# A change to a kernel

A Trainium2 kernel in raw Bass. Each change is traced through the code before it is run; then its result is given, and at the end why.

## The inputs

The reference program's inputs, by name, type and shape:

~~~text
x: float32 [2048, 64]
adj: int32 [2048, 2048]
L0_gnn_W: float32 [64, 64]
L0_gnn_a: float32 [128, 1]
L1_gnn_w_k: float32 [64, 8]
L1_gnn_w_q: float32 [64, 8]
L2_gnn_W: float32 [64, 64]
L2_gnn_a: float32 [128, 1]
L3_gnn_W: float32 [64, 64]
L3_gnn_a: float32 [128, 1]
~~~

## The kernel

This version passes the check below. Parts that the changes do not touch are left out, as marked.

~~~python
from contextlib import ExitStack
import concourse.bass as bass
from concourse import mybir
ALU = mybir.AluOpType
ACT = mybir.ActivationFunctionType
F32 = mybir.dt.float32
BF16 = mybir.dt.bfloat16
F16 = mybir.dt.float16
F8 = mybir.dt.float8e4
U8 = mybir.dt.uint8
AX_X = mybir.AxisListType.X
def graph_layers(nc, x_in, adj_in, weights_in, out, slopes):
    PART = 128
    F = 64
    N = x_in.shape[1] // F * PART
    NT = N // PART
    GT = 4
    NG = NT // GT
    GW = GT * PART
    FV = F + 1
    E = 8
    NL = 3
    LW = 2 * F + 2
    STACK = 9 * E
    STACKM = STACK + 3
    SCORE_SCALE = 1.0 / float(E) ** 0.5
    LN_EPS = 1e-5
    LENGTH_BOUND = float(F) ** 0.5 * 1.001
    BEHIND = 3
    HALF = F * 2
    VP = 2 * FV
    PART_SCALE = 2.0 ** 12
    LN_PART_SCALE = 12 * 0.6931471805599453
    ROUNDING = 2.0 ** -8
    HIDE = 2.0 ** 40
    with ExitStack() as ctx:
        def sb(name, shape, dt):
            return ctx.enter_context(nc.sbuf_tensor(name, shape, dt))
        def sem(name):
            return ctx.enter_context(nc.semaphore(name))
# ... lines 41 to 45 left out
        wts = sb("wts", [F, NL * LW + 2 * E], F32)
# ... lines 47 to 56 left out
        xT = sb("xT", [PART, NG, GW], F32)
# ... lines 58 to 60 left out
        kT, qT = stackT[0:STACKM, 0], stackT[0:STACKM, 1]
        prob16 = prob[:, :, :, :].bitcast(F16).rearrange("p g t (a i) -> p g t a i", a=2)
        val16 = val[:, :, :, :].bitcast(F16)
# ... lines 64 to 77 left out
        stats = sb("stats", [PART, 2, GT, 6], F32)
        mv = sb("mv", [PART, 2, GT, 2], F32)
        v, rstd = (sb(n, [PART, 2, 2, GT], F32) for n in ("v", "rstd"))
        kq = sb("kq", [PART, 3, GT, 2 * E], F32)
        kq_part = sb("kq_part", [PART, 3, GT, 2 * E], BF16)
        k_stack = sb("k_stack", [PART, NT, STACKM], BF16)
        q_stack = y[:, :, :].bitcast(BF16)[:, :, 0:STACKM]
        mx = sb("mx", [PART, 3, NT], F32)
        psum = ctx.enter_context(nc.psum_tensor("psum", [PART, 8, 512], F32))
        TR, SRC, WH, MISC = 4, 5, 6, 7
        def acc(b):
            return psum[:, 2 + b % 2, 0:GT * FV].rearrange("p (t f) -> p t f", f=FV)
        def first_sums(q):
            return psum[:, q // 2, (q % 2) * VP:(q % 2) * VP + HALF + 1]
        def product_sums(k, q):
            return psum[:, k % 2, q * HALF:(q + 1) * HALF]
        def wh(b):
            return psum[:, b, 0:GT * (F + 2)].rearrange("p (t f) -> p t f", f=F + 2)
        def tiles(g):
            return slice(g * GT, (g + 1) * GT)
        def src_bank(k):
            return psum[:, (SRC, WH, TR, MISC)[k] if k < NG else SRC, :]
        def turn_bank(n):
            return psum[0:F, (TR, SRC, WH, MISC)[n] if n < NG else TR, :]
        SLOT = [0, 1, 0]
# ... lines 103 to 121 left out
        shift_ready = sem("shift_ready")
        tr_done = sem("tr_done")
        xT_ready = sem("xT_ready")
# ... lines 125 to 147 left out
        x_ready = sem("x_ready")
        hn_ready = sem("hn_ready")
        kq_done = sem("kq_done")
        kq_step = sem("kq_step")
        stacks_ready = sem("stacks_ready")
        stackT_done = sem("stackT_done")
        stackT_ready = sem("stackT_ready")
        parts_step = sem("parts_step")
# ... lines 156 to 166 left out
        mT_done = sem("mT_done")
        mT_ready = sem("mT_ready")
# ... lines 169 to 174 left out
        va_read = sem("va_read")
        rows_ready = sem("rows_ready")
        va_part = sem("va_part")
        va_ready = sem("va_ready")
        res_ready = sem("res_ready")
        def norm_at(layer, g):
            return layer * NG + g
        def turn_at(al, g):
            return {0: 0, "h": 1, 1: 2, 2: 3}[al] * NG + g
        LAYER = [0, 2, 3]
        TERM = [1.0, 0.5, 0.0, 1.0 / 6.0]
        block = ctx.enter_context(nc.Block())
        @block.sync
        def _(sp):
            sp.dma_start(x[:, :, :], x_in.rearrange("p (t f) -> p t f", f=F)).then_inc(x_loaded, 16)
            sp.dma_start(wts[:, :], weights_in).then_inc(w_loaded, 16)
            for g in range(NG):
                sp.wait_ge(x_ready, 3 * NG + g + 1)
                sp.dma_start(out[:, g * GT * F:(g + 1) * GT * F],
                             x[:, tiles(g), :].rearrange("p t f -> p (t f)")).then_inc(stored, 16)
            sp.wait_ge(stored, 16 * NG)
        def norm_pool(pool, layer, g):
            i = norm_at(layer, g)
            b = i % 2
            if layer == 0:
                pool.wait_ge(length_ready, 4 * (g + 1))
                pool.tensor_tensor(rstd[:, b], v[:, b], powers[:, 0:2, :], ALU.pow).then_inc(rstd_ready, 1)
            else:
                pool.wait_ge(mv_ready, i + 1)
                pool.tensor_scalar(v[:, b, 0, :], mv[:, b, :, 1], LN_EPS, None, ALU.add).then_inc(v_ready, 1)
                pool.wait_ge(v_ready, i + 1 - NG)
                pool.tensor_tensor(rstd[:, b, 0, :], v[:, b, 0, :], powers[:, 0, :], ALU.pow).then_inc(rstd_ready, 1)
        @block.gpsimd
        def _(pool):
            pool.memset(ident[:, :], 0.0).then_inc(zeroed, 1)
            for g in range(NG):
                for c in range(4):
                    pool.dma_start(adj[:, g, 4 * c:4 * c + 4, :],
                                   adj_in[g, :, 4 * c * GW:(4 * c + 4) * GW].rearrange("p (t i) -> p t i", i=GW),
                                   max_dma_last_dim=8192).then_inc(adj_loaded[4 * g + c], 16)
                    if g == 0 and c == 0:
                        pool.wait_ge(zeroed, 1)
                        pool.affine_select(out=ident[:, :], in_=ident[:, :], compare_op=ALU.not_equal, fill=1.0,
                                           base=0, pattern=[[-1, PART]], channel_multiplier=1).then_inc(ident_ready, 1)
            pool.wait_ge(wnorm_ready, 1)
            pool.tensor_tensor(w_norm2[:, 1:NL], w_norm[:, 1:NL], powers[:, 2, 0:NL - 1], ALU.pow).then_inc(wnorm_ready, 1)
            pool.wait_ge(wnorm_ready, 2)
            pool.tensor_scalar(shift[:, 1:NL, 0], w_norm2[:, 1:NL], LENGTH_BOUND, 1e-6, ALU.mult, ALU.add).then_inc(bound_ready, 1)
            for layer in range(4):
                for g in range(NG):
                    norm_pool(pool, layer, g)
        def turned_act(act, n, g):
            act.wait_ge(tr_done, n + 1)
            act.activation(xT[0:F, g, :], turn_bank(n), ACT.Copy).then_inc(xT_ready, 1)
        def weights_act(act, al, g):
            k = al * NG + g
            act.wait_ge(shift_ready, 3 * (al + 1))
            act.wait_ge(d_ready, k + 1)
            act.activation(b_col[:, al % 2, tiles(g)], d_col[:, tiles(g)], ACT.Exp, bias=shift[:, al, 2:3],
                           scale=1.0 - slopes[al]).then_inc(b_ready, 1)
            act.activation(val[:, SLOT[al], tiles(g), F], d_col[:, tiles(g)], ACT.Exp, bias=shift[:, al, 3:4],
                           scale=slopes[al]).then_inc(weight_ready, 1)
        def row_act(act, al, g):
            k = al * NG + g
            act.wait_ge(src_done, k + 1)
            act.activation(r_row[:, g, :], src_bank(k), ACT.Relu, bias=shift[:, al, 1:2],
                           scale=1.0 - slopes[al]).then_inc(relu_ready, 1)
            act.wait_ge(relu_ready, k + 1)
            act.activation(r_row[:, g, :], r_row[:, g, :], ACT.Exp, scale=-1.0).then_inc(r_ready, 1)
        def elu_act(act, al, g):
            k = al * NG + g
            act.wait_ge(h_ready, k + 1)
            act.activation(e[:, k % 2], h[:, k % 2], ACT.Relu, scale=-1.0).then_inc(neg_ready, 1)
            act.wait_ge(neg_ready, k + 1)
            act.activation(e[:, k % 2], e[:, k % 2], ACT.Exp, scale=-1.0).then_inc(e_ready, 1)
        def next_inputs_act(act, al, g):
            turned_act(act, turn_at(al, g), g)
            weights_act(act, al, g)
            row_act(act, al, g)
        def hide_act(act, g):
            act.wait_ge(p_ready, (g + 1) * NT)
            for c in range(4):
                t = slice(4 * c, 4 * c + 4)
                act.activation(hidden[:, g, t, :], adj[:, g, t, :], ACT.Copy, bias=-1.0, saturate=False).then_inc(hidden_ready, 1)
        def show_act(act, g):
            for c in range(4):
                t = slice(4 * c, 4 * c + 4)
                act.activation(adj[:, g, t, :], hidden[:, g, t, :], ACT.Copy, bias=1.0).then_inc(adj_back, 1)
        def sums_act(act, k):
            act.wait_ge(sums_done, k + 1)
            if k > 1:
                act.wait_ge(acc_done, k - 1)
            act.activation(sumsT[0:FV, k % 2, :], psum[0:FV, k % 2, :], ACT.Copy).then_inc(sumsT_ready, 1)
        def layer1_act(act):
            for g in range(NG):
                if g == NG - 1:
                    turned_act(act, turn_at("h", g), g)
                for which, dst in ((0, kT), (1, qT)):
                    act.wait_ge(stackT_done, 2 * g + which + 1)
                    act.activation(dst[0:STACKM, g, :], turned_stack(which), ACT.Copy).then_inc(stackT_ready, 1)
            for n in range(NT * 2):
                if not copied_by_act(n):
# ... lines 277 to 281 left out
                else:
                    to = max_stage[:, copies(n) % 2]
                    if copies(n) > 4:
                        act.wait_ge(rowmax_ready, nth_copied(copies(n) - 2) - 1)
                act.activation(to, max_pair(n), ACT.Copy).then_inc(max_copied, 1)
            for g in range(NG):
                act.wait_ge(mT_done, g + 1)
                act.activation(kT[0:STACKM, g, :], turned_stack(g % 2), ACT.Copy).then_inc(mT_ready, 1)
            for n in range(NG * NT // 2):
                act.wait_ge(scores_done, n + 1)
                if n > 2:
# ... lines 293 to 301 left out
        def max_pair(n):
            return psum[:, 2 * (n % 4):2 * (n % 4) + 2, :]
        def copied_by_act(n):
            return n % 4 != 3
        def copies(n):
            return n + 1 - (n + 1) // 4
        def nth_copied(i):
            return i - 1 + (i - 1) // 3
        def pair(n):
            return psum[:, 2 + 2 * (n % 3):4 + 2 * (n % 3), :]
        def attention(n):
            g, c = divmod(n, NT // 2)
            return prob16[:, g, 2 * c:2 * c + 2]
        def part_by_act(n):
            return n % 2 == 1
        def turned_stack(which):
            return psum[0:STACKM, [SRC, MISC][which], :].bitcast(BF16)[:, 0:GW]
        @block.scalar
        def _(act):
            act.wait_ge(consts_ready, 1)
            for g in range(NG):
                turned_act(act, turn_at(0, g), g)
            for g in range(NG):
                weights_act(act, 0, g)
            for g in range(NG):
                row_act(act, 0, g)
            for g in range(NG):
                sums_act(act, g)
                if g > 0:
                    turned_act(act, turn_at("h", g - 1), g - 1)
                elu_act(act, 0, g)
                if g < NG - 1:
                    hide_act(act, g)
            layer1_act(act)
            for al in range(1, NL):
                for g in range(NG):
                    sums_act(act, al * NG + g)
                    elu_act(act, al, g)
                    if al == 1:
                        next_inputs_act(act, 2, g)
        def block_dve(dve, al, g, jt):
            if jt == 0:
                dve.wait_ge(r_ready, al * NG + g + 1)
                if al > 0:
                    dve.wait_ge(adj_back, 4 * (g + 1))
                if al == 1:
                    dve.wait_ge(va_done, 3 * NG + g + 1)
                if al == 2:
                    dve.wait_ge(sums_done, NG + g + 1)
            if jt % GT == 0:
                dve.wait_ge(b_ready, al * NG + jt // GT + 1)
                if al == 0:
                    dve.wait_ge(adj_loaded[4 * g + jt // 4], 16)
            dve.scalar_tensor_tensor(out=prob[:, g, jt, :], in0=r_row[:, g, :], scalar=b_col[:, al % 2, jt:jt + 1],
                                     in1=adj[:, g, jt, :], op0=ALU.max, op1=ALU.mult).then_inc(p_ready, 1)
# ... lines 357 to 376 left out
        def layer_norm_dve(dve, layer, g, step):
            i = norm_at(layer, g)
            b = i % 2
            if step == 0:
                dve.wait_ge(y_ready, i + 1)
                for q in range(GT):
                    last = dve.bn_stats(stats[:, b, q, :], y[:, g * GT + q, :])
                last.then_inc(stats_ready, 1)
            if step == 1:
                dve.wait_ge(stats_ready, i + 1)
                for q in range(GT):
                    last = dve.bn_aggr(mv[:, b, q, :], stats[:, b, q, :])
                last.then_inc(mv_ready, 1)
                if layer == 0:
                    variance = mv[:, b, :, 1]
                    dve.wait_ge(mv_ready, i + 1)
                    dve.tensor_scalar(v[:, b, 0, :], variance, LN_EPS, None, ALU.add).then_inc(length_ready, 1)
                    dve.wait_ge(length_ready, 4 * g + 1)
                    dve.reciprocal(v[:, b, 1, :], v[:, b, 0, :]).then_inc(length_ready, 1)
                    dve.wait_ge(length_ready, 4 * g + 2)
                    dve.scalar_tensor_tensor(out=v[:, b, 1, :], in0=variance, scalar=float(F), in1=v[:, b, 1, :],
                                             op0=ALU.mult, op1=ALU.mult).then_inc(length_ready, 1)
                    dve.wait_ge(length_ready, 4 * g + 3)
                    dve.tensor_scalar(v[:, b, 1, :], v[:, b, 1, :], 1e-24, None, ALU.max).then_inc(length_ready, 1)
            if step == 2:
                dve.wait_ge(mv_ready, i + 1)
                dve.wait_ge(rstd_ready, i + 1)
                for q in range(GT):
                    last = dve.tensor_scalar(x[:, g * GT + q, :], y[:, g * GT + q, :], mv[:, b, q, 0:1],
                                             rstd[:, b, 0, q:q + 1], ALU.subtract, ALU.mult)
                last.then_inc(x_ready, 1)
        def unit_rows_dve(dve, g):
            dve.wait_ge(x_ready, g + 1)
            dve.tensor_tensor(y[:, tiles(g), :], x[:, tiles(g), :],
                              rstd[:, norm_at(0, g) % 2, 1, :].unsqueeze(2).to_broadcast([PART, GT, F]),
                              ALU.mult).then_inc(hn_ready, 1)
        def d_dve(dve, al, g):
            dve.wait_ge(wh_done, al * NG + g + 1)
            dve.tensor_copy(d_col[:, tiles(g)], wh(g if al == 0 else WH)[:, :, F + 1]).then_inc(d_ready, 1)
        def values_dve(dve, al, g):
            dve.wait_ge(weight_ready, al * NG + g + 1)
            v_g = val[:, SLOT[al], tiles(g), :]
            dve.tensor_tensor(v_g[:, :, 0:F], wh(g if al == 0 else WH)[:, :, 0:F],
                              v_g[:, :, F:F + 1].to_broadcast([PART, GT, F]), ALU.mult).then_inc(val_ready, 1)
        def split_rows_dve(dve, g):
            dve.wait_ge(hn_ready, g + 1)
            rows = y[:, tiles(g), :]
            v16 = val16[:, 1, tiles(g), :]
            dve.tensor_scalar(v16[:, :, 0:F], rows, PART_SCALE, None, ALU.mult).then_inc(parts_step, 1)
            dve.wait_ge(parts_step, 2 * g + 1)
            dve.scalar_tensor_tensor(out=v16[:, :, F:HALF], in0=rows, scalar=PART_SCALE, in1=v16[:, :, 0:F],
                                     op0=ALU.mult, op1=ALU.subtract).then_inc(parts_step, 1)
        def keys_dve(dve, g):
            src = psum[:, WH, 0:GT * 2 * E].rearrange("p (t f) -> p t f", f=2 * E)
            dve.wait_ge(kq_done, g + 1)
            n = 6 * g
            dve.tensor_copy(kq[:, 0], src).then_inc(kq_step, 1)
            for a in range(3):
                n += 1
                dve.wait_ge(kq_step, n)
                dve.tensor_copy(kq_part[:, a], kq[:, a]).then_inc(kq_step, 1)
                if a < 2:
                    n += 1
                    dve.wait_ge(kq_step, n)
                    dve.tensor_tensor(kq[:, a + 1], kq[:, a], kq_part[:, a], ALU.subtract).then_inc(kq_step, 1)
            dve.wait_ge(kq_step, n + 1)
            ks = k_stack[:, tiles(g), 0:STACK].rearrange("p t (a c e) -> p t a c e", a=3, c=3)
            qs = q_stack[:, tiles(g), 0:STACK].rearrange("p t (a c e) -> p t a c e", a=3, c=3)
            for a in range(3):
                dve.tensor_copy(ks[:, :, a, :, :], kq_part[:, a, :, 0:E].unsqueeze(2).to_broadcast([PART, GT, 3, E]))
                last = dve.tensor_copy(qs[:, :, :, a, :],
                                       kq_part[:, a, :, E:2 * E].unsqueeze(2).to_broadcast([PART, GT, 3, E]))
            last = dve.memset(q_stack[:, tiles(g), STACK:STACKM], 1.0)
            last.then_inc(stacks_ready, 1)
        BESIDE = {6: "elu0", 7: "elu1", 8: "elu2", 9: "elu3", 10: "norm0", 11: "norm1", 13: "norm2",
                  14: "unit", 15: "split", 19: "d", 20: "values", 22: "keys"}
        BESIDE_EARLY = {4: "elu0", 5: "elu1", 6: "elu2", 7: "elu3", 8: "norm0", 9: "norm1", 10: "norm2",
                        11: "d, values"}
        BESIDE_LAST = {1: "elu0", 2: "elu1", 3: "hide0, elu2", 4: "elu3", 5: "norm0", 7: "norm1", 8: "hide1",
                       9: "norm2", 10: "unit", 11: "hide2, split", 12: "hide3, keys"}
        def group_step_dve(dve, al, g, at):
            schedule = BESIDE if g < NG - 1 or al == 2 else BESIDE_LAST if al == 0 else BESIDE_EARLY
            for what in schedule.get(at, "").split(", "):
                step = int(what[-1]) if what[-1:].isdigit() else 0
                if what.startswith("elu"):
                    elu_dve(dve, al, g, step)
                if what.startswith("norm"):
                    layer_norm_dve(dve, LAYER[al], g, step)
                if what.startswith("hide"):
                    hide_dve(dve, step)
                if al == 0 and what == "unit":
                    unit_rows_dve(dve, g)
                if al == 0 and what == "split":
                    split_rows_dve(dve, g)
                if al == 0 and what == "keys":
                    keys_dve(dve, g)
                if al == 1 and what == "d":
                    d_dve(dve, 2, g)
                if al == 1 and what == "values":
                    values_dve(dve, 2, g)
        def hide_dve(dve, c):
            t = slice(4 * c, 4 * c + 4)
            dve.tensor_scalar(hidden[:, NG - 1, t, :], adj[:, NG - 1, t, :], -1.0, None, ALU.add,
                              saturate=False).then_inc(hidden_last, 1)
# ... lines 481 to 485 left out
                    if n >= (k + 1) * NT:
                        group_step_dve(dve, al, g, n - (k + 1) * NT)
        def product_dve(dve, n, g):
            k = n * NG + g
            b = k % 2
            rows = h[:, b]
            v16 = val16[:, n % 2, tiles(g), :]
            dve.wait_ge(va_done, k + 1)
            if n == 0:
                for c in range(2):
                    sums = psum[:, c, 0:2 * VP].rearrange("p (t f) -> p t f", f=VP)
                    dve.reciprocal(rinv[:, g * GT + 2 * c:g * GT + 2 * c + 2], sums[:, :, HALF])
                    last = dve.tensor_reduce(e[:, b, 2 * c:2 * c + 2, :], sums[:, :, 0:HALF].rearrange("p t (a f) -> p t f a", a=2),
                                             AX_X, ALU.add)
            else:
                last = dve.tensor_reduce(e[:, b], psum[:, b, :].rearrange("p (t a f) -> p t f a", t=GT, a=2), AX_X, ALU.add)
            last.then_inc(va_read, 1)
            dve.wait_ge(va_read, k + 1)
            dve.tensor_tensor(rows, e[:, b], rinv[:, tiles(g)].unsqueeze(2).to_broadcast([PART, GT, F]),
                              ALU.mult).then_inc(rows_ready, 1)
            dve.wait_ge(rows_ready, k + 1)
            if n < 3:
                dve.tensor_copy(v16[:, :, 0:F], rows).then_inc(va_part, 1)
                dve.wait_ge(va_part, k + 1)
                dve.tensor_tensor(v16[:, :, F:HALF], rows, v16[:, :, 0:F], ALU.subtract).then_inc(va_ready, 1)
            if n == 2:
                return
            before = x if n == 0 else y
            if n > 0:
                dve.wait_ge(res_ready, (NG if n == 3 else 0) + g + 1)
            dve.scalar_tensor_tensor(out=y[:, tiles(g), :], in0=rows, scalar=TERM[n] / PART_SCALE,
                                     in1=before[:, tiles(g), :], op0=ALU.mult,
                                     op1=ALU.add).then_inc(y_ready if n == 3 else res_ready, 1)
        def layer1_dve(dve):
# ... lines 520 to 553 left out
            for n in range(NG * NT // 2):
                g, c = divmod(n, NT // 2)
                to = attention(n)
                if part_by_act(n):
                    dve.wait_ge(part_act, n // 2 + 1)
                else:
                    dve.wait_ge(exp_done, n + 1)
                    dve.tensor_copy(to[:, :, 0, :], att_stage[n % 3]).then_inc(part_dve, 1)
                    dve.wait_ge(part_dve, n // 2 + 1)
                dve.tensor_tensor(to[:, :, 1, :], att_stage[n % 3], to[:, :, 0, :], ALU.subtract).then_inc(pa_ready, 1)
                if g > 0 and c == BEHIND - 1:
                    product_dve(dve, 0, g - 1)
            product_dve(dve, 0, NG - 1)
            for n in range(1, 4):
                for g in range(NG):
                    product_dve(dve, n, g)
                    if n == 3:
                        for step in range(3):
                            layer_norm_dve(dve, 1, g, step)
                        d_dve(dve, 1, g)
                        values_dve(dve, 1, g)
                        for jt in range(g * GT, (g + 1) * GT):
                            block_dve(dve, 1, 0, jt)
        @block.vector
        def _(dve):
            dve.memset(ones[:, :], 1.0)
# ... lines 580 to 626 left out
        def turn_pe(pe, n, src, g, given, count):
            pe.wait_ge(given, count)
            if n >= NG:
                pe.wait_ge(xT_ready, n)
            if n == NG:
                pe.wait_ge(relu_ready, NG)
            for q in range(GT):
                last = pe.transpose(turn_bank(n)[:, q * PART:(q + 1) * PART], src[:, g * GT + q, 0:F], ident[:, :])
            last.then_inc(tr_done, 1)
        def wh_pe(pe, al, g):
            k = al * NG + g
            pe.wait_ge(xT_ready, turn_at(al, g) + 1)
            if al > 0 and g > 0:
                pe.wait_ge(val_ready, k)
            for q in range(GT):
                last = pe.matmul(wh(g if al == 0 else WH)[:, q, :], xT[0:F, g, q * PART:(q + 1) * PART], w_ext[:, al, :],
                                 start=(q == 0), stop=(q == GT - 1), skip_group_check=True)
            last.then_inc(wh_done, 1)
        def src_pe(pe, al, g):
            k = al * NG + g
            if al == 0:
                pe.wait_ge(xT_ready, NG)
            else:
                pe.wait_ge(relu_ready, k)
            pe.matmul(src_bank(k), w_src[:, al, :], xT[0:F, g, :], start=True, stop=True).then_inc(src_done, 1)
        def group_pe(pe, al, g):
            if al == 0:
                turn_pe(pe, turn_at("h", g), y, g, hn_ready, g + 1)
                pe.wait_ge(xT_ready, turn_at("h", g) + 1)
                if g > 0:
                    pe.wait_ge(stacks_ready, g)
                for q in range(GT):
                    last = pe.matmul(psum[:, WH, q * 2 * E:(q + 1) * 2 * E], xT[0:F, g, q * PART:(q + 1) * PART],
                                     wts[:, NL * LW:NL * LW + 2 * E], start=(q == 0), stop=(q == GT - 1),
                                     skip_group_check=True)
                last.then_inc(kq_done, 1)
            if al == 1:
                turn_pe(pe, turn_at(2, g), x, g, x_ready, 2 * NG + g + 1)
                wh_pe(pe, 2, g)
                src_pe(pe, 2, g)
        def turn_back_pe(pe, k):
            pe.wait_ge(sumsT_ready, k + 1)
            if k > 1:
                pe.wait_ge(h_ready, k - 1)
            for q in range(GT):
                last = pe.transpose(acc(k)[:, q, :], sumsT[0:FV, k % 2, q * PART:(q + 1) * PART], ident[0:FV, 0:FV])
            last.then_inc(acc_done, 1)
        def group_sums_pe(pe, al, g):
            k = al * NG + g
            for jt in range(NT):
                pe.wait_ge(p_ready, k * NT + jt + 1)
                if jt % GT == 0:
                    pe.wait_ge(val_ready, al * NG + jt // GT + 1)
                if jt == 0 and al == 0:
                    pe.wait_ge(val_ready, NG)
                if jt == 0 and al == 1:
                    pe.wait_ge(va_read, 4 * NG)
                if jt == 0 and k > 1:
                    pe.wait_ge(sumsT_ready, k - 1)
                last = pe.matmul(psum[0:FV, k % 2, :], val[:, SLOT[al], jt, :], prob[:, g, jt, :],
                                 start=(jt == 0), stop=(jt == NT - 1))
                if jt == NT - 1:
                    last.then_inc(sums_done, 1)
                if jt == 1 and (g > 0 or al == 2):
                    turn_back_pe(pe, k - 1)
                if al == 0 and jt == 2 and g > 1:
                    group_pe(pe, 0, g - 2)
                if al == 1 and jt == 11 and g == 0:
                    inputs_pe(pe, 1, NG - 1)
                if al == 1 and jt == 14 and g > 0:
                    group_pe(pe, 1, g - 1)
                if al == 2 and jt == 11 and g == 0:
                    group_pe(pe, 1, NG - 1)
            if g == NG - 1 and al != 1:
                turn_back_pe(pe, k)
            if g == NG - 1 and al == 0:
                group_pe(pe, 0, NG - 2)
        def turn_stack_pe(pe, which, g, stack):
            for q in range(GT):
                last = pe.transpose(turned_stack(which)[:, q * PART:(q + 1) * PART], stack[:, g * GT + q, :], identb[:, :])
            return last
        def layer1_pe(pe):
            for g in range(NG):
                if g == NG - 1:
                    group_pe(pe, 0, g)
                pe.wait_ge(stacks_ready, g + 1)
                if g == 0:
                    pe.wait_ge(relu_ready, NG)
                for which, stack in ((0, k_stack), (1, q_stack)):
# ... lines 716 to 738 left out
                last.then_inc(rowmax_turned, 1)
            for g in range(NG):
                pe.wait_ge(m_step, 5)
                if g > 1:
                    pe.wait_ge(mT_ready, g - 1)
                turn_stack_pe(pe, g % 2, g, k_stack).then_inc(mT_done, 1)
            pe.wait_ge(mT_ready, NG)
            pairs = NT // 2
            for n in range(NG * pairs + BEHIND):
                if n < NG * pairs:
                    if n > 2:
                        pe.wait_ge(exp_done, n - 2)
                    for a in range(2):
                        last = scores_pe(pe, pair(n)[:, a, :], 2 * (n % pairs) + a, n // pairs, STACKM)
                    last.then_inc(scores_done, 1)
                if n >= BEHIND:
                    g, c = divmod(n - BEHIND, pairs)
                    pe.wait_ge(pa_ready, n - BEHIND + 1)
                    if c == 0 and g > 0:
                        pe.wait_ge(va_read, g)
                    for jt in (2 * c, 2 * c + 1):
                        for q in range(GT):
# ... lines 761 to 766 left out
            for n in range(1, 4):
                for g in range(NG):
                    k = n * NG + g
                    pe.wait_ge(va_read, max(k - 1, NG))
                    for q in range(GT):
                        for jt in range(NT):
                            if g == 0 and q == 0 and jt % GT == 0:
                                pe.wait_ge(va_ready, (n - 1) * NG + jt // GT + 1)
                            for a in range(2):
                                last = pe.matmul(product_sums(k, q), prob16[:, g, jt, a, q * PART:(q + 1) * PART],
                                                 val16[:, (n + 1) % 2, jt, 0:HALF], start=(q == 0 and jt == 0 and a == 0),
                                                 stop=(jt == NT - 1 and a == 1), skip_group_check=True)
                    last.then_inc(va_done, 1)
                    if n == 3 and g > 0:
                        inputs_pe(pe, 1, g - 1)
        def scores_pe(pe, to, jt, g, rows):
            pe.matmul(to, hide[:, :], hidden[:, g, jt, :], start=True, stop=False)
            return pe.matmul(to, qT[0:rows, jt // GT, (jt % GT) * PART:(jt % GT + 1) * PART], kT[0:rows, g, :],
                             start=False, stop=True)
        def inputs_pe(pe, al, g):
            turn_pe(pe, turn_at(al, g), x, g, x_ready, NG * (LAYER[al] - 1) + g + 1)
            wh_pe(pe, al, g)
            src_pe(pe, al, g)
        @block.tensor
        def _(pe):
            pe.wait_ge(ident_ready, 1)
            pe.wait_ge(x_loaded, 16)
            for g in range(NG):
                turn_pe(pe, turn_at(0, g), x, g, x_loaded, 16)
            pe.wait_ge(arep_ready, 1)
            pe.wait_ge(w_loaded, 16)
            for al in range(NL):
                last = pe.matmul(psum[0:F, al, 0:PART + 2], wts[:, al * LW + F:al * LW + 2 * F], a_rep[al],
                                 start=True, stop=True)
            last.then_inc(wa_done, 1)
            pe.wait_ge(wcopy_ready, 1)
            for g in range(NG):
                wh_pe(pe, 0, g)
            for g in range(NG - 1):
                src_pe(pe, 0, g)
            pe.wait_ge(wsq_ready, 1)
            pe.wait_ge(consts_ready, 1)
            pe.matmul(psum[:, MISC, 256:256 + NL - 1], ones[:, :], w_dst2[:, 1:NL], start=True, stop=True).then_inc(wnorm_done, 1)
            pe.wait_ge(dmax_part, 1)
            pe.wait_ge(wnorm_ready, 1)
            pe.transpose(psum[0:1, MISC, 0:PART], dmax[:, :], ident[:, :]).then_inc(dmax_turned, 1)
            pe.wait_ge(dmax_one, 1)
            pe.matmul(psum[:, MISC, 384:385], ones[0:1, :], dmax1[:, :], start=True, stop=True).then_inc(dmax_spread, 1)
            pe.wait_ge(dmax_ready, 1)
            src_pe(pe, 0, 3)
            for al in range(NL):
                for g in range(NG):
                    group_sums_pe(pe, al, g)
                if al == 0:
                    layer1_pe(pe)
def kernel(x, adj, L0_gnn_W, L0_gnn_a, L1_gnn_w_k, L1_gnn_w_q, L2_gnn_W, L2_gnn_a, L3_gnn_W, L3_gnn_a):
# ... lines 823 to 838 left out
    args = [nc.dram_tensor(name, a.shape, _mybir.dt.from_np(a.dtype), kind="ExternalInput").ap()
            for name, a in arrays.items()]
    out = nc.dram_tensor("out_rows", x_rows.shape, _mybir.dt.float32, kind="ExternalOutput").ap()
# ... lines 842 to 845 left out
~~~

## The check

Each version is built for the chip and then run in the instruction-level simulator with its race detector on. The run must end, and the outputs must be finite and agree with the reference within bounds. A version can fail by a data race, a semaphore race, a deadlock, NaN or inf, wrong values, a read of memory that it has not written, or a refusal by the build. The simulator fills memory that was never written with NaN and refuses most reads of bytes that still belong to an earlier tile.

## Change 1, to the kernel above

~~~diff
--- before.py
+++ after.py
@@ -78,6 +78,7 @@
         stats = sb("stats", [PART, 2, GT, 6], F32)
         mv = sb("mv", [PART, 2, GT, 2], F32)
         v, rstd = (sb(n, [PART, 2, 2, GT], F32) for n in ("v", "rstd"))
+        h_scaled = sb("h_scaled", [PART, GT, F], F32)
         kq = sb("kq", [PART, 3, GT, 2 * E], F32)
         kq_part = sb("kq_part", [PART, 3, GT, 2 * E], BF16)
         k_stack = sb("k_stack", [PART, NT, STACKM], BF16)
@@ -148,7 +149,10 @@
         x_ready = sem("x_ready")
         hn_ready = sem("hn_ready")
         kq_done = sem("kq_done")
+        kq_read = sem("kq_read")
         kq_step = sem("kq_step")
+        kq_last_step = sem("kq_last_step")
+        stacks_last = sem("stacks_last")
         stacks_ready = sem("stacks_ready")
         stackT_done = sem("stackT_done")
         stackT_ready = sem("stackT_ready")
@@ -204,6 +208,33 @@
                 pool.tensor_scalar(v[:, b, 0, :], mv[:, b, :, 1], LN_EPS, None, ALU.add).then_inc(v_ready, 1)
                 pool.wait_ge(v_ready, i + 1 - NG)
                 pool.tensor_tensor(rstd[:, b, 0, :], v[:, b, 0, :], powers[:, 0, :], ALU.pow).then_inc(rstd_ready, 1)
+        def split_rows(engine, g):
+            rows = y[:, tiles(g), :]
+            v16 = val16[:, 1, tiles(g), :]
+            scaled = h_scaled[:, :, :]
+            engine.wait_ge(hn_ready, g + 1)
+            engine.tensor_scalar(scaled, rows, PART_SCALE, None, ALU.mult).then_inc(parts_step, 1)
+            engine.wait_ge(parts_step, 3 * g + 1)
+            engine.tensor_copy(v16[:, :, 0:F], scaled).then_inc(parts_step, 1)
+            engine.wait_ge(parts_step, 3 * g + 2)
+            engine.tensor_tensor(v16[:, :, F:HALF], scaled, v16[:, :, 0:F], ALU.subtract).then_inc(parts_step, 1)
+        def keys(engine, g, step, n, ready):
+            for a in range(3):
+                if a > 0:
+                    engine.wait_ge(step, n)
+                engine.tensor_copy(kq_part[:, a], kq[:, a]).then_inc(step, 1)
+                n += 1
+                if a < 2:
+                    engine.wait_ge(step, n)
+                    engine.tensor_tensor(kq[:, a + 1], kq[:, a], kq_part[:, a], ALU.subtract).then_inc(step, 1)
+                    n += 1
+            engine.wait_ge(step, n)
+            ks = k_stack[:, tiles(g), 0:STACK].rearrange("p t (a c e) -> p t a c e", a=3, c=3)
+            qs = q_stack[:, tiles(g), 0:STACK].rearrange("p t (a c e) -> p t a c e", a=3, c=3)
+            for a in range(3):
+                engine.tensor_copy(ks[:, :, a, :, :], kq_part[:, a, :, 0:E].unsqueeze(2).to_broadcast([PART, GT, 3, E]))
+                engine.tensor_copy(qs[:, :, :, a, :], kq_part[:, a, :, E:2 * E].unsqueeze(2).to_broadcast([PART, GT, 3, E]))
+            engine.memset(q_stack[:, tiles(g), STACK:STACKM], 1.0).then_inc(ready, 1)
         @block.gpsimd
         def _(pool):
             pool.memset(ident[:, :], 0.0).then_inc(zeroed, 1)
@@ -220,7 +251,13 @@
             pool.tensor_tensor(w_norm2[:, 1:NL], w_norm[:, 1:NL], powers[:, 2, 0:NL - 1], ALU.pow).then_inc(wnorm_ready, 1)
             pool.wait_ge(wnorm_ready, 2)
             pool.tensor_scalar(shift[:, 1:NL, 0], w_norm2[:, 1:NL], LENGTH_BOUND, 1e-6, ALU.mult, ALU.add).then_inc(bound_ready, 1)
-            for layer in range(4):
+            for g in range(NG):
+                norm_pool(pool, 0, g)
+                split_rows(pool, g)
+                if g < NG - 1:
+                    pool.wait_ge(kq_read, g + 1)
+                    keys(pool, g, kq_step, 5 * g, stacks_ready)
+            for layer in range(1, 4):
                 for g in range(NG):
                     norm_pool(pool, layer, g)
         def turned_act(act, n, g):
@@ -236,6 +273,7 @@
                            scale=slopes[al]).then_inc(weight_ready, 1)
         def row_act(act, al, g):
             k = al * NG + g
+            act.wait_ge(shift_ready, 3 * al + 1)
             act.wait_ge(src_done, k + 1)
             act.activation(r_row[:, g, :], src_bank(k), ACT.Relu, bias=shift[:, al, 1:2],
                            scale=1.0 - slopes[al]).then_inc(relu_ready, 1)
@@ -251,6 +289,12 @@
             turned_act(act, turn_at(al, g), g)
             weights_act(act, al, g)
             row_act(act, al, g)
+        def keys_act(act, g):
+            act.wait_ge(kq_done, g + 1)
+            if g > 0:
+                act.wait_ge(stacks_ready, g)
+            act.activation(kq[:, 0], psum[:, WH, 0:GT * 2 * E].rearrange("p (t f) -> p t f", f=2 * E),
+                           ACT.Copy).then_inc(kq_read, 1)
         def hide_act(act, g):
             act.wait_ge(p_ready, (g + 1) * NT)
             for c in range(4):
@@ -269,6 +313,7 @@
             for g in range(NG):
                 if g == NG - 1:
                     turned_act(act, turn_at("h", g), g)
+                    keys_act(act, g)
                 for which, dst in ((0, kT), (1, qT)):
                     act.wait_ge(stackT_done, 2 * g + which + 1)
                     act.activation(dst[0:STACKM, g, :], turned_stack(which), ACT.Copy).then_inc(stackT_ready, 1)
@@ -286,7 +331,7 @@
                 act.activation(to, max_pair(n), ACT.Copy).then_inc(max_copied, 1)
             for g in range(NG):
                 act.wait_ge(mT_done, g + 1)
-                act.activation(kT[0:STACKM, g, :], turned_stack(g % 2), ACT.Copy).then_inc(mT_ready, 1)
+                act.activation(kT[0:STACKM, g, :], turned_stack(2 + g), ACT.Copy).then_inc(mT_ready, 1)
             for n in range(NG * NT // 2):
                 act.wait_ge(scores_done, n + 1)
                 if n > 2:
@@ -315,20 +360,23 @@
         def part_by_act(n):
             return n % 2 == 1
         def turned_stack(which):
-            return psum[0:STACKM, [SRC, MISC][which], :].bitcast(BF16)[:, 0:GW]
+            return psum[0:STACKM, (SRC, MISC, 6, 7, 0, 1)[which], :].bitcast(BF16)[:, 0:GW]
         @block.scalar
         def _(act):
             act.wait_ge(consts_ready, 1)
             for g in range(NG):
                 turned_act(act, turn_at(0, g), g)
+            row_act(act, 0, 0)
             for g in range(NG):
                 weights_act(act, 0, g)
-            for g in range(NG):
+            for g in range(1, NG):
                 row_act(act, 0, g)
             for g in range(NG):
+                if g > 0:
+                    turned_act(act, turn_at("h", g - 1), g - 1)
                 sums_act(act, g)
                 if g > 0:
-                    turned_act(act, turn_at("h", g - 1), g - 1)
+                    keys_act(act, g - 1)
                 elu_act(act, 0, g)
                 if g < NG - 1:
                     hide_act(act, g)
@@ -418,42 +466,12 @@
             v_g = val[:, SLOT[al], tiles(g), :]
             dve.tensor_tensor(v_g[:, :, 0:F], wh(g if al == 0 else WH)[:, :, 0:F],
                               v_g[:, :, F:F + 1].to_broadcast([PART, GT, F]), ALU.mult).then_inc(val_ready, 1)
-        def split_rows_dve(dve, g):
-            dve.wait_ge(hn_ready, g + 1)
-            rows = y[:, tiles(g), :]
-            v16 = val16[:, 1, tiles(g), :]
-            dve.tensor_scalar(v16[:, :, 0:F], rows, PART_SCALE, None, ALU.mult).then_inc(parts_step, 1)
-            dve.wait_ge(parts_step, 2 * g + 1)
-            dve.scalar_tensor_tensor(out=v16[:, :, F:HALF], in0=rows, scalar=PART_SCALE, in1=v16[:, :, 0:F],
-                                     op0=ALU.mult, op1=ALU.subtract).then_inc(parts_step, 1)
-        def keys_dve(dve, g):
-            src = psum[:, WH, 0:GT * 2 * E].rearrange("p (t f) -> p t f", f=2 * E)
-            dve.wait_ge(kq_done, g + 1)
-            n = 6 * g
-            dve.tensor_copy(kq[:, 0], src).then_inc(kq_step, 1)
-            for a in range(3):
-                n += 1
-                dve.wait_ge(kq_step, n)
-                dve.tensor_copy(kq_part[:, a], kq[:, a]).then_inc(kq_step, 1)
-                if a < 2:
-                    n += 1
-                    dve.wait_ge(kq_step, n)
-                    dve.tensor_tensor(kq[:, a + 1], kq[:, a], kq_part[:, a], ALU.subtract).then_inc(kq_step, 1)
-            dve.wait_ge(kq_step, n + 1)
-            ks = k_stack[:, tiles(g), 0:STACK].rearrange("p t (a c e) -> p t a c e", a=3, c=3)
-            qs = q_stack[:, tiles(g), 0:STACK].rearrange("p t (a c e) -> p t a c e", a=3, c=3)
-            for a in range(3):
-                dve.tensor_copy(ks[:, :, a, :, :], kq_part[:, a, :, 0:E].unsqueeze(2).to_broadcast([PART, GT, 3, E]))
-                last = dve.tensor_copy(qs[:, :, :, a, :],
-                                       kq_part[:, a, :, E:2 * E].unsqueeze(2).to_broadcast([PART, GT, 3, E]))
-            last = dve.memset(q_stack[:, tiles(g), STACK:STACKM], 1.0)
-            last.then_inc(stacks_ready, 1)
         BESIDE = {6: "elu0", 7: "elu1", 8: "elu2", 9: "elu3", 10: "norm0", 11: "norm1", 13: "norm2",
-                  14: "unit", 15: "split", 19: "d", 20: "values", 22: "keys"}
+                  14: "unit", 19: "d", 20: "values"}
         BESIDE_EARLY = {4: "elu0", 5: "elu1", 6: "elu2", 7: "elu3", 8: "norm0", 9: "norm1", 10: "norm2",
                         11: "d, values"}
         BESIDE_LAST = {1: "elu0", 2: "elu1", 3: "hide0, elu2", 4: "elu3", 5: "norm0", 7: "norm1", 8: "hide1",
-                       9: "norm2", 10: "unit", 11: "hide2, split", 12: "hide3, keys"}
+                       9: "norm2", 10: "unit", 11: "hide2", 12: "hide3, keys"}
         def group_step_dve(dve, al, g, at):
             schedule = BESIDE if g < NG - 1 or al == 2 else BESIDE_LAST if al == 0 else BESIDE_EARLY
             for what in schedule.get(at, "").split(", "):
@@ -466,10 +484,11 @@
                     hide_dve(dve, step)
                 if al == 0 and what == "unit":
                     unit_rows_dve(dve, g)
-                if al == 0 and what == "split":
-                    split_rows_dve(dve, g)
                 if al == 0 and what == "keys":
-                    keys_dve(dve, g)
+                    dve.wait_ge(kq_read, NG)
+                    dve.wait_ge(stacks_ready, NG - 1)
+                    dve.wait_ge(parts_step, 3 * (NG - 1) + 1)
+                    keys(dve, g, kq_last_step, 0, stacks_last)
                 if al == 1 and what == "d":
                     d_dve(dve, 2, g)
                 if al == 1 and what == "values":
@@ -486,10 +505,11 @@
                     if n >= (k + 1) * NT:
                         group_step_dve(dve, al, g, n - (k + 1) * NT)
         def product_dve(dve, n, g):
+            product_sums_dve(dve, n, g)
+            product_rows_dve(dve, n, g)
+        def product_sums_dve(dve, n, g):
             k = n * NG + g
             b = k % 2
-            rows = h[:, b]
-            v16 = val16[:, n % 2, tiles(g), :]
             dve.wait_ge(va_done, k + 1)
             if n == 0:
                 for c in range(2):
@@ -500,6 +520,11 @@
             else:
                 last = dve.tensor_reduce(e[:, b], psum[:, b, :].rearrange("p (t a f) -> p t f a", t=GT, a=2), AX_X, ALU.add)
             last.then_inc(va_read, 1)
+        def product_rows_dve(dve, n, g):
+            k = n * NG + g
+            b = k % 2
+            rows = h[:, b]
+            v16 = val16[:, n % 2, tiles(g), :]
             dve.wait_ge(va_read, k + 1)
             dve.tensor_tensor(rows, e[:, b], rinv[:, tiles(g)].unsqueeze(2).to_broadcast([PART, GT, F]),
                               ALU.mult).then_inc(rows_ready, 1)
@@ -554,6 +579,8 @@
             for n in range(NG * NT // 2):
                 g, c = divmod(n, NT // 2)
                 to = attention(n)
+                if g > 0 and c == BEHIND - 1:
+                    product_sums_dve(dve, 0, g - 1)
                 if part_by_act(n):
                     dve.wait_ge(part_act, n // 2 + 1)
                 else:
@@ -561,19 +588,25 @@
                     dve.tensor_copy(to[:, :, 0, :], att_stage[n % 3]).then_inc(part_dve, 1)
                     dve.wait_ge(part_dve, n // 2 + 1)
                 dve.tensor_tensor(to[:, :, 1, :], att_stage[n % 3], to[:, :, 0, :], ALU.subtract).then_inc(pa_ready, 1)
-                if g > 0 and c == BEHIND - 1:
-                    product_dve(dve, 0, g - 1)
+                if g > 0 and c == BEHIND + 1:
+                    product_rows_dve(dve, 0, g - 1)
             product_dve(dve, 0, NG - 1)
             for n in range(1, 4):
                 for g in range(NG):
                     product_dve(dve, n, g)
                     if n == 3:
-                        for step in range(3):
-                            layer_norm_dve(dve, 1, g, step)
+                        early = range((g - 1) * GT, g * GT) if g > 0 else ()
+                        layer_norm_dve(dve, 1, g, 0)
+                        layer_norm_dve(dve, 1, g, 1)
+                        for jt in early[:2]:
+                            block_dve(dve, 1, 0, jt)
+                        layer_norm_dve(dve, 1, g, 2)
+                        for jt in early[2:]:
+                            block_dve(dve, 1, 0, jt)
                         d_dve(dve, 1, g)
                         values_dve(dve, 1, g)
-                        for jt in range(g * GT, (g + 1) * GT):
-                            block_dve(dve, 1, 0, jt)
+            for jt in range((NG - 1) * GT, NT):
+                block_dve(dve, 1, 0, jt)
         @block.vector
         def _(dve):
             dve.memset(ones[:, :], 1.0)
@@ -649,21 +682,20 @@
             else:
                 pe.wait_ge(relu_ready, k)
             pe.matmul(src_bank(k), w_src[:, al, :], xT[0:F, g, :], start=True, stop=True).then_inc(src_done, 1)
-        def group_pe(pe, al, g):
-            if al == 0:
-                turn_pe(pe, turn_at("h", g), y, g, hn_ready, g + 1)
-                pe.wait_ge(xT_ready, turn_at("h", g) + 1)
-                if g > 0:
-                    pe.wait_ge(stacks_ready, g)
-                for q in range(GT):
-                    last = pe.matmul(psum[:, WH, q * 2 * E:(q + 1) * 2 * E], xT[0:F, g, q * PART:(q + 1) * PART],
-                                     wts[:, NL * LW:NL * LW + 2 * E], start=(q == 0), stop=(q == GT - 1),
-                                     skip_group_check=True)
-                last.then_inc(kq_done, 1)
-            if al == 1:
-                turn_pe(pe, turn_at(2, g), x, g, x_ready, 2 * NG + g + 1)
-                wh_pe(pe, 2, g)
-                src_pe(pe, 2, g)
+        def keys_pe(pe, g):
+            pe.wait_ge(xT_ready, turn_at("h", g) + 1)
+            if g > 0:
+                pe.wait_ge(kq_read, g)
+            for q in range(GT):
+                last = pe.matmul(psum[:, WH, q * 2 * E:(q + 1) * 2 * E], xT[0:F, g, q * PART:(q + 1) * PART],
+                                 wts[:, NL * LW:NL * LW + 2 * E], start=(q == 0), stop=(q == GT - 1),
+                                 skip_group_check=True)
+            last.then_inc(kq_done, 1)
+        def turn_rows_pe(pe, al, g):
+            turn_pe(pe, turn_at(al, g), x, g, x_ready, NG * LAYER[al - 1] + g + 1 if al == 2 else NG + g + 1)
+        def inputs_pe(pe, al, g):
+            wh_pe(pe, al, g)
+            src_pe(pe, al, g)
         def turn_back_pe(pe, k):
             pe.wait_ge(sumsT_ready, k + 1)
             if k > 1:
@@ -679,8 +711,8 @@
                     pe.wait_ge(val_ready, al * NG + jt // GT + 1)
                 if jt == 0 and al == 0:
                     pe.wait_ge(val_ready, NG)
-                if jt == 0 and al == 1:
-                    pe.wait_ge(va_read, 4 * NG)
+                if jt == 0 and al == 1 and g < 2:
+                    pe.wait_ge(va_read, 4 * NG - 1 + g)
                 if jt == 0 and k > 1:
                     pe.wait_ge(sumsT_ready, k - 1)
                 last = pe.matmul(psum[0:FV, k % 2, :], val[:, SLOT[al], jt, :], prob[:, g, jt, :],
@@ -689,18 +721,26 @@
                     last.then_inc(sums_done, 1)
                 if jt == 1 and (g > 0 or al == 2):
                     turn_back_pe(pe, k - 1)
-                if al == 0 and jt == 2 and g > 1:
-                    group_pe(pe, 0, g - 2)
-                if al == 1 and jt == 11 and g == 0:
+                if al == 0 and g > 0 and jt == 15:
+                    turn_pe(pe, turn_at("h", g - 1), y, g - 1, hn_ready, g)
+                if al == 0 and g > 1 and jt == 1:
+                    keys_pe(pe, g - 2)
+                if al == 1 and g == 0 and jt == 7:
+                    turn_rows_pe(pe, 1, NG - 1)
+                if al == 1 and g == 0 and jt == 9:
                     inputs_pe(pe, 1, NG - 1)
-                if al == 1 and jt == 14 and g > 0:
-                    group_pe(pe, 1, g - 1)
-                if al == 2 and jt == 11 and g == 0:
-                    group_pe(pe, 1, NG - 1)
+                if al == 1 and g > 0 and jt == 13:
+                    turn_rows_pe(pe, 2, g - 1)
+                if al == 1 and g > 0 and jt == 15:
+                    inputs_pe(pe, 2, g - 1)
+                if al == 2 and g == 0 and jt == 9:
+                    turn_rows_pe(pe, 2, NG - 1)
+                if al == 2 and g == 0 and jt == 11:
+                    inputs_pe(pe, 2, NG - 1)
             if g == NG - 1 and al != 1:
                 turn_back_pe(pe, k)
             if g == NG - 1 and al == 0:
-                group_pe(pe, 0, NG - 2)
+                keys_pe(pe, NG - 2)
         def turn_stack_pe(pe, which, g, stack):
             for q in range(GT):
                 last = pe.transpose(turned_stack(which)[:, q * PART:(q + 1) * PART], stack[:, g * GT + q, :], identb[:, :])
@@ -708,8 +748,11 @@
         def layer1_pe(pe):
             for g in range(NG):
                 if g == NG - 1:
-                    group_pe(pe, 0, g)
-                pe.wait_ge(stacks_ready, g + 1)
+                    turn_pe(pe, turn_at("h", g), y, g, hn_ready, g + 1)
+                    keys_pe(pe, g)
+                    pe.wait_ge(stacks_last, 1)
+                else:
+                    pe.wait_ge(stacks_ready, g + 1)
                 if g == 0:
                     pe.wait_ge(relu_ready, NG)
                 for which, stack in ((0, k_stack), (1, q_stack)):
@@ -739,13 +782,14 @@
                 last.then_inc(rowmax_turned, 1)
             for g in range(NG):
                 pe.wait_ge(m_step, 5)
-                if g > 1:
-                    pe.wait_ge(mT_ready, g - 1)
-                turn_stack_pe(pe, g % 2, g, k_stack).then_inc(mT_done, 1)
-            pe.wait_ge(mT_ready, NG)
+                turn_stack_pe(pe, 2 + g, g, k_stack).then_inc(mT_done, 1)
             pairs = NT // 2
             for n in range(NG * pairs + BEHIND):
                 if n < NG * pairs:
+                    if n % pairs == 0:
+                        pe.wait_ge(mT_ready, n // pairs + 1)
+                    if n == 2:
+                        pe.wait_ge(mT_ready, 2)
                     if n > 2:
                         pe.wait_ge(exp_done, n - 2)
                     for a in range(2):
@@ -753,6 +797,9 @@
                     last.then_inc(scores_done, 1)
                 if n >= BEHIND:
                     g, c = divmod(n - BEHIND, pairs)
+                    if n == BEHIND:
+                        pe.wait_ge(parts_step, 3 * NG)
+                        pe.wait_ge(mT_ready, NG)
                     pe.wait_ge(pa_ready, n - BEHIND + 1)
                     if c == 0 and g > 0:
                         pe.wait_ge(va_read, g)
@@ -768,25 +815,23 @@
                 for g in range(NG):
                     k = n * NG + g
                     pe.wait_ge(va_read, max(k - 1, NG))
-                    for q in range(GT):
-                        for jt in range(NT):
-                            if g == 0 and q == 0 and jt % GT == 0:
-                                pe.wait_ge(va_ready, (n - 1) * NG + jt // GT + 1)
+                    for jt in range(NT):
+                        if g == 0 and jt % GT == 0:
+                            pe.wait_ge(va_ready, (n - 1) * NG + jt // GT + 1)
+                        for q in range(GT):
                             for a in range(2):
                                 last = pe.matmul(product_sums(k, q), prob16[:, g, jt, a, q * PART:(q + 1) * PART],
                                                  val16[:, (n + 1) % 2, jt, 0:HALF], start=(q == 0 and jt == 0 and a == 0),
                                                  stop=(jt == NT - 1 and a == 1), skip_group_check=True)
+                        if n == 3 and g > 0 and jt == 11:
+                            turn_rows_pe(pe, 1, g - 1)
+                        if n == 3 and g > 0 and jt == 14:
+                            inputs_pe(pe, 1, g - 1)
                     last.then_inc(va_done, 1)
-                    if n == 3 and g > 0:
-                        inputs_pe(pe, 1, g - 1)
         def scores_pe(pe, to, jt, g, rows):
             pe.matmul(to, hide[:, :], hidden[:, g, jt, :], start=True, stop=False)
             return pe.matmul(to, qT[0:rows, jt // GT, (jt % GT) * PART:(jt % GT + 1) * PART], kT[0:rows, g, :],
                              start=False, stop=True)
-        def inputs_pe(pe, al, g):
-            turn_pe(pe, turn_at(al, g), x, g, x_ready, NG * (LAYER[al] - 1) + g + 1)
-            wh_pe(pe, al, g)
-            src_pe(pe, al, g)
         @block.tensor
         def _(pe):
             pe.wait_ge(ident_ready, 1)
~~~

### Trace

1. Hunks in order.
 - New SBUF `h_scaled` (1 KiB per partition); new semaphores `kq_read`, `kq_last_step`, `stacks_last`.
 - `split_rows` and `keys` become shared functions. Pool splits groups 0..3 and builds keys 0..2; DVE builds keys 3.
 - `row_act` gains `shift_ready >= 3*al+1`, and row 0 moves before the weights.
 - `keys_act` copies bank WH (6) into `kq[:, 0]`. `turned_act` moves ahead of `sums_act`.
 - The mT transposes move from banks 5/7 to banks 6, 7, 0, 1.
 - `product_dve` is split in two. The layer-2 blocks are spread between the norms.
 - PE: `group_pe` is removed and its parts move to other `jt`. The `va_read` wait is loosened, the mT waits become finer, and the product loop becomes jt-outer.

 The shapes are NT=16, NG=4, GT=4 (four adjacency chunks of four tiles).

2. Does the key path of layer 1 close on itself? ACT trip g=1 runs turned h0, `sums_act(1)`, then `keys_act(0)`, which needs `kq_done` 1.
 - PE issues `keys_pe(0)` in group 2 at jt=1, after `turn_back_pe(1)`. That needs `sumsT_ready` 2, which ACT gave before `keys_act`. It also needs `p_ready` up to 34, from DVE blocks 0 and 1 of group 2.
 - DVE elu work of g=1 starts at step 6, so nothing earlier waits on ACT.
 - Pool's `norm_pool(0,1)` now sits behind `keys(0)`. DVE first needs `rstd_ready` 2 at step 13 of group 2. No cycle here.

3. Middle and last trips.
 - g=2: `keys_pe(1)` in group 3 at jt=1 waits `kq_read` 1. `keys_act(1)` waits `stacks_ready` 1.
 - g=3: turned h2 comes from group 3 jt=15, where `hn_ready` 3 comes from DVE step 14. `keys_act(2)` needs `kq_done` 3, which PE issues after `turn_back_pe(3)` (`sumsT_ready` 4 and `h_ready` 2, both given).
 - Then `elu_act(3)` runs, and pool reaches norm 3 after keys 2. DVE `unit` gives `hn_ready` 4.
 - In `layer1_act`, ACT turns stacks 0..2 from `stacks_ready` 1..3, then h3, then `keys_act(3)`, giving `kq_read` 4. DVE keys 3 gives `stacks_last`. The chain ends.

4. Counts inside `keys`: three copies and two subtracts make 5 increments, and the bases are 0, 5, 10. For g=1 the waits are 6, 7, 8, 9 and 10, each the count of the preceding step. DVE uses its own `kq_last_step` from 0, so in `keys` two engines never raise one semaphore. `stacks_ready` stops at 3; the printed waits ask at most 3, PE using `stacks_last` for g=3. Lines of `layer1_dve` and `layer1_pe` that might name it are left out and not guessed.

5. Who protects `kq`, `kq_part` and y?
 - ACT rewrites `kq[:, 0]` after `stacks_ready` g, raised by the memset behind all stack copies. The Trainium skill's GPSIMD page warns that consecutive Pool instructions are no barrier between cores when one reads partitions that another core wrote. Here every operand keeps its own partitions, and each dependent read has a `step` or `parts_step` wait.
 - `q_stack` overlays y. Pool reads y only in the first op of `split_rows`, waited at `3*g+1`. PE's h transposes precede `kq_done`, hence `kq_read`. DVE keys 3 waits `parts_step` 10, which is exactly that first op for g=3.

6. Is `h_scaled` overwritten while the last subtract reads it? Between groups g and g+1 pool passes through `keys(g)`, waiting on semaphores of later Pool instructions, and each core serves its own partitions in sequence. Groups 0..2 all have that interval; group 3 has no successor. The suspicion falls.

7. `val16` slot 1: pool writes 12 `parts_step` increments. The first attention product is at n=3, where PE waits `parts_step` 12. Covered by `pe.wait_ge(parts_step, 3 * NG)`.

8. mT banks. `turned_stack(2+g)` gives 6, 7, 0, 1. `pair(0)` is 2-3, `pair(1)` is 4-5, `pair(2)` is 6-7. At n=2 PE waits `mT_ready` 2, so banks 6 and 7 have been read by ACT. Banks 0 and 1 are written by the first sums at n=3, behind `mT_ready` 4. `kT[g]` is read at n=8g behind `mT_ready` g+1. The earlier max work lies behind `m_step` 5, whose producer is partly left out; the transposes waited on it before too, and a full row maximum needs every max pair.

9. `row_act(0,0)` early: `shift_ready` 1 must mean column 1 of layer 0. The writer is left out. Deadlock is excluded by print: `weights_act` formerly waited for `shift_ready` 3 immediately after the turns, so none of the three needs anything ACT does after them. `src_done` 1 comes from PE before the dmax work. Which column is first is not shown, so this remains a risk.

10. Split product. At DVE n=8g+2 `product_sums_dve` waits `va_done` g. PE finishes that group at its n=8g+2, needing `pa_ready` 8g and `exp_done` 8g, all earlier than DVE's present n. `e[:, b]` survives until c=4 because the next sums use the other b. `rows` waits on `va_read`, and `rinv` precedes that increment.

11. jt-outer products: only q=0, jt=0, a=0 has start. Per the Trainium skill's PSUM page, a first matmul clears the bits of the whole bank, and later ones overwrite where the bit is clear. q=1..3 first overwrite and then add, so the interleaving keeps the sums. The `va_ready` waits at jt 0, 4, 8, 12 still precede each tile's read.

12. n=3 and layer 2.
 - `turn_rows_pe(1,0)` at (3,1) jt=11 needs `x_ready` 5, given by DVE norm step 2 of g=0. `inputs_pe` at jt=14 gives `wh_done` 5 for `d_dve(1,0)`.
 - For g=1 DVE runs blocks 0 and 1 with `r_ready` 5 and `va_done` 13 met.
 - For the last, group sums (1,0) does jt 0..7, then the turn needs `x_ready` 8. DVE reaches it after blocks 8 and 9. `inputs_pe(1,3)` follows jt=9, before `val_ready` 8 is needed at jt=12.
 - `va_read` 15 guards bank 0 (product 14) and 16 guards bank 1 (product 15): the right parities. `val` slot 1 is free, since n=3 reads slot 0.

13. Layer 3: `turn_rows_pe(2,g-1)` needs `x_ready` 8+g, matching norm step 13, with inputs at jt=15. At (2,0) jt=9 PE waits for DVE step 10, whose needs (`acc_done` 8 from jt=1) are met. Inputs at jt=11 match `d` at step 11, as before. TR reuse waits `xT_ready` n; WH reuse waits `val_ready` k, and the key bank waits `kq_read` g.

14. Legality: pool touches only SBUF (`kq`, not PSUM), and ACT reads PSUM bank 6 into fp32 SBUF. The space total cannot be formed, and the growth is 1 KiB.

15. Weighing: no cycle, unordered pair or wrong count was found. The riskiest new access is pool's `q_stack` write over y, closed by `pool.wait_ge(kq_read, g + 1)`. The residual risk is the unseen order of the `shift_ready` increments and any unseen use of a changed semaphore. A pass is expected.

Verdict before the run: it passes the check (chance of passing: 79 in 100).

### Result

The version passed the check.

## Why change 1 passed

A near version failed with a data race:

~~~text
RaceCondition: Single-core race (core 0)
WRITE(y) without proper synchronization with prior op READ(y) which is Pool instruction #75, but this WRITE is only synchronized with Pool instructions through #74.
Prior Instruction I-171 :  PL TensorScalarPtr wait:S[hn_ready]>=4 out=[dt.float32@h_scaled_set:[[256, 128], [1, 256]]] in=[dt.float32@y_set+768:[[1024, 128], [1, 256]], 4096] op0=AluOpType.mult reverse0=False op1=AluOpType.bypass reverse1=False apply_transpose=False is_tensor_scalar_addr=False is_scalar_tensor_tensor=False is_tensor_tensor_scan=False negate_second_output=False  update:S[parts_step]++1
[cut]
~~~

From that version to this one:

~~~diff
--- before.py
+++ after.py
@@ -488,4 +488,5 @@
                     dve.wait_ge(kq_read, NG)
                     dve.wait_ge(stacks_ready, NG - 1)
+                    dve.wait_ge(parts_step, 3 * (NG - 1) + 1)
                     keys(dve, g, kq_last_step, 0, stacks_last)
                 if al == 1 and what == "d":
@@ -798,4 +799,5 @@
                     g, c = divmod(n - BEHIND, pairs)
                     if n == BEHIND:
+                        pe.wait_ge(parts_step, 3 * NG)
                         pe.wait_ge(mT_ready, NG)
                     pe.wait_ge(pa_ready, n - BEHIND + 1)
~~~

The easiest place to break is `y`, because `q_stack` is a bitcast view of it. Change 1 moves the row split to Pool, while DVE still builds the last group's keys. DVE's writes into `q_stack[:, tiles(3)]` can then meet Pool's read of `rows = y[:, tiles(g), :]`. Before the change both ran on DVE, the split first, and `keys_dve` waited on its own `kq_step` counts before it wrote `q_stack`.

The line that keeps it right is `dve.wait_ge(parts_step, 3 * (NG - 1) + 1)`. Groups 0 to 2 give 9 increments, and the 10th is raised by the first op of `split_rows(pool, 3)`, the only Pool op that reads group 3's rows of `y`.

The near version lacks that wait. Its message names Pool #75, a read at `y_set+768` (3 × 256, group 3), with `wait:S[hn_ready]>=4` and `update:S[parts_step]++1`: exactly that op. The write is ordered only through #74, likely the `norm_pool` power that raises `rstd_ready` to 4. `kq_read` orders ACT and PE work, and `stacks_ready` 3 ends at Pool's group 2; neither covers #75.

The deciding rule is that a write needs a wait, direct or through another engine, on an increment raised by the other engine's read or by a later compute instruction or drain of that engine; code and message show it for this pair. That the near version would go wrong on a chip is not run.

The trace in hindsight. Step 5 decided it: it named the overlay of `q_stack` on `y` and the `parts_step` 10 wait for DVE's keys of group 3.

Step 2 is false in "nothing earlier waits on ACT": block 0 of group 2 waits `r_ready` 3 and `b_ready` 1, both raised by ACT. ACT raises them before its `sums_act` loop, so the conclusion of no cycle stands.

Step 15 ranks Pool's write, closed by `kq_read`, as the riskiest, yet the near version broke at DVE's write, which step 5 had covered.

Step 9 rested on the left-out writer of `shift_ready`, and step 8 partly on the left-out producer of `m_step`. The pass settles both for the simulator.

To carry over. When work that shared one engine's queue is split between two engines, find every view of the buffers involved and check that each overwriting op comes after a wait, direct or through another engine, on an increment raised by the other engine's last read or by a later compute instruction or drain of that engine, including for the one group handled differently.
